# A change to a kernel

A Trainium2 kernel in raw Bass. Each change is traced through the code before it is run; then its result is given, and at the end why.

## The inputs

From the reference program:

~~~python
kernel_name = 'mk_recurrent_d4_jaxref_r8_427dd6'
~~~

The reference program's inputs, by name, type and shape:

~~~text
L0_attn_x: float32 [32, 256, 128]
L0_attn_Wq: float32 [128, 128]
L0_attn_bq: float32 [128]
L0_attn_Wk: float32 [128, 128]
L0_attn_bk: float32 [128]
L0_attn_Wv: float32 [128, 128]
L0_attn_bv: float32 [128]
L0_attn_Wbeta: float32 [128, 16]
L0_attn_bbeta: float32 [16]
L0_attn_Wo: float32 [128, 128]
L0_attn_bo: float32 [128]
L0_ffn_fast_b: float32 [16, 16]
L0_ffn_w_fc: float32 [512, 128]
L0_ffn_w_proj: float32 [128, 512]
L0_ffn_u: float32 [512, 16]
L0_ffn_v: float32 [16, 128]
L0_ffn_gate: float32 []
L1_attn_w_in: float32 [128, 128]
L1_attn_w_out: float32 [128, 128]
L1_attn_w_gate: float32 [128, 128]
L1_attn_b_gate: float32 [128]
L1_attn_log_decay: float32 [64]
L1_attn_frequency: float32 [64]
L1_attn_coupling: float32 [4, 16, 16]
L1_attn_w_mlp1: float32 [512, 128]
L1_attn_b_mlp1: float32 [512]
L1_attn_w_mlp2: float32 [128, 512]
L1_attn_b_mlp2: float32 [128]
L1_attn_ln1_g: float32 [128]
L1_attn_ln1_b: float32 [128]
L1_attn_ln2_g: float32 [128]
L1_attn_ln2_b: float32 [128]
L1_ffn_router_w: float32 [128, 8]
L1_ffn_w1: float32 [8, 128, 512]
L1_ffn_w2: float32 [8, 512, 128]
L1_ffn_bias: float32 [1, 1, 128]
L2_attn_ln1_g: float32 [128]
L2_attn_ln1_b: float32 [128]
L2_attn_in_proj_w: float32 [128, 512]
L2_attn_conv_w: float32 [256, 1, 4]
L2_attn_conv_b: float32 [256]
L2_attn_x_proj_w: float32 [256, 32]
L2_attn_dt_proj_w: float32 [16, 256]
L2_attn_dt_proj_b: float32 [256]
L2_attn_A_log: float32 [256, 16]
L2_attn_D_skip: float32 [256]
L2_attn_out_proj_w: float32 [256, 128]
L2_attn_ln2_g: float32 [128]
L2_attn_ln2_b: float32 [128]
L2_attn_q_w: float32 [128, 128]
L2_attn_k_w: float32 [128, 32]
L2_attn_v_w: float32 [128, 32]
L2_attn_o_w: float32 [128, 128]
L2_attn_ln3_g: float32 [128]
L2_attn_ln3_b: float32 [128]
L2_attn_w1: float32 [128, 512]
L2_attn_w2: float32 [512, 128]
L2_attn_w3: float32 [128, 512]
L2_ffn_W_proj: float32 [128, 128]
L2_ffn_b_proj: float32 [128]
L2_ffn_W_gate: float32 [128, 8]
L2_ffn_W1: float32 [8, 128, 512]
L2_ffn_b1: float32 [8, 512]
L2_ffn_ln1_g: float32 [8, 512]
L2_ffn_ln1_b: float32 [8, 512]
L2_ffn_W2: float32 [8, 512, 128]
L2_ffn_b2: float32 [8, 128]
L2_ffn_ln_g: float32 [128]
L2_ffn_ln_b: float32 [128]
L3_attn_in_proj_w: float32 [512, 128]
L3_attn_in_proj_b: float32 [512]
L3_attn_conv_w: float32 [256, 4]
L3_attn_conv_b: float32 [256]
L3_attn_A_log: float32 [16, 256]
L3_attn_D: float32 [256]
L3_attn_x_proj_w: float32 [96, 256]
L3_attn_dt_proj_w: float32 [256, 64]
L3_attn_dt_proj_b: float32 [256]
L3_attn_out_proj_w: float32 [128, 256]
L3_attn_out_proj_b: float32 [128]
L3_ffn_w_up: float32 [512, 128]
L3_ffn_w_down: float32 [128, 512]
~~~

## The kernel

This version passes the check below. Parts that the changes do not touch are left out, as marked.

~~~python
from contextlib import ExitStack, contextmanager
import concourse.bass as bass
from concourse import mybir
F32 = mybir.dt.float32
BF16 = mybir.dt.bfloat16
ALU = mybir.AluOpType
ACT = mybir.ActivationFunctionType
AX = mybir.AxisListType.X
P = 128
B, T = 32, 256
N = B * T
TILE = 512
NT = N // TILE
U = 4
EPS = 1e-5
@contextmanager
def phase(nc, names):
    stage = nc.next_id()
    sems = [nc.alloc_semaphore(f"{n}_{stage}") for n in names.split()]
    with nc.Block() as block:
        yield (block, *sems)
    nc.clear_and_free_semaphores(sems)
    nc.all_engine_barrier()
class Chain:
    def __init__(self, eng, sem, start=0):
        self.eng, self.sem, self.start, self.n = eng, sem, start, 0
    def then(self, ins):
        ins.then_inc(self.sem, 1)
        self.n += 1
        self.eng.wait_ge(self.sem, self.start + self.n)
# ... lines 31 to 44 stand in the diff
                sp.dma_start(keep, src).then_inc(kept, 16)
# ... lines 46 to 93 stand in the diff
        def _(sp):
            for dst, src in pairs:
                sp.dma_start(dst, src).then_inc(loaded, 16)
            sp.wait_ge(loaded, 16 * len(pairs))
@contextmanager
def weights(nc, groups, name, w):
    src, cols = groups[name]
    with nc.sbuf_tensor(f"w_{name}_{nc.next_id()}", [P, src.shape[1]], F32) as sb:
        load(nc, name + "_loaded", [(sb[:], src)])
        yield {**w, **{k: sb[:, a:b] for k, (a, b) in cols.items()}}
H0, D0 = 16, 8
HL = 4
STEPS = TILE // B
HD = HL * D0
def delta_ffn(nc, w, wfc_t, wproj_t, xn, x_in, x_out):
    HH = HL // 2
    PAIRS = STEPS // 2
    NP = NT * PAIRS
    HALF = 2 * HH * D0
    M = 4
    with ExitStack() as ctx:
        def sb(name, shape):
            return ctx.enter_context(nc.sbuf_tensor("d_" + name, shape, F32))
        proj = ctx.enter_context(nc.psum_tensor("proj", [P, 4, TILE], F32))
        oproj = ctx.enter_context(nc.psum_tensor("oproj", [P, TILE], F32))
        up = ctx.enter_context(nc.psum_tensor("d_up", [P, 2, TILE], F32))
        down = ctx.enter_context(nc.psum_tensor("d_down", [P, TILE], F32))
        fm = sb("fm", [P, 4, TILE])
        tm = sb("tm", [P, 2, 4, TILE])
        sqk = sb("sqk", [P, STEPS * HL, D0])
# ... lines 124 to 143 left out
        (block, projected, evacuated, turned, sqk_ready, norm2, norm1, shifted, rn_ready, parts, m_ready, c_ready, prepared, s_gated,
         stepped, state_ready, sq_ready, o_part, o_turned, o_projected, s_ready, h_ready, relu_ready, r2_ready, y_ready,
         g_ready, mixed, gated, x_in0, x_in1) = ctx.enter_context(phase(
# ... lines 147 to 164 left out
            def out(a):
                pe.wait_ge(o_turned, a + 1)
                if a:
                    pe.wait_ge(s_ready, a)
                nc.tensor.matmul(oproj[:], w["Wo"], o_fm[:], start=True, stop=True).then_inc(o_projected, 1)
# ... lines 170 to 193 left out
        def _(act):
            def evacuate(a):
                if a:
                    act.wait_ge(turned, a)
                for n, name in enumerate(("bq", "bk", "bv", "bbeta")):
                    act.wait_ge(projected, a * 4 + n + 1)
                    nc.scalar.activation(fm[:, n], proj[:, n], ACT.Identity if n < 3 else ACT.Sigmoid,
                                         bias=w[name]).then_inc(evacuated, 1)
# ... lines 202 to 204 left out
            def out(a):
                act.wait_ge(o_projected, a + 1)
                if a >= 2:
                    act.wait_ge(gated, a - 1)
                nc.scalar.activation(s[:, a % 2], oproj[:], ACT.Identity, bias=w["bo"]).then_inc(s_ready, 1)
            def ffn(a):
                for m in range(M):
# ... lines 212 to 217 left out
                    nc.scalar.activation(r2[:, m], r[:, m % 2], ACT.Square).then_inc(r2_ready, 1)
# ... lines 219 to 235 left out
        def _(pool):
# ... lines 237 to 251 left out
            def keys(a):
# ... lines 253 to 261 left out
                first, second = (ap[:, a % 2].rearrange("p n f c -> p (n f) c") for ap in (k2, kb))
                G.tensor_tensor(cross[:].rearrange("p nh d -> p (nh d)"), first[:, :, 0:HH * D0], second[:, :, HH * D0:],
# ... lines 264 to 310 left out
        def _(dve):
# ... lines 312 to 337 left out
            def pair(i, p):
                n = i * PAIRS + p
                old, one, two = state[:, (n + 2) % 3, 1], state[:, n % 3, 0], state[:, n % 3, 1]
# ... lines 341 to 362 left out
                for f in range(2):
                    dve.wait_ge(stepped, n * 10 + f + 9)
                    V.tensor_tensor(two[:, at[f]], one[:, at[f]], outer[:, f, HS:], ALU.add).then_inc(state_ready, 1)
# ... lines 366 to 390 left out
def ternary_weights(nc, w, wfc_t, wproj_t):
    with ExitStack() as ctx:
# ... lines 393 to 399 left out
        pst = ctx.enter_context(nc.psum_tensor("tw_pst", [P, 4, P], F32))
        psl = ctx.enter_context(nc.psum_tensor("tw_psl", [P, TILE], F32))
        block, chain, fc_ready, fc_turned, low1, low1s, low2, fc_done, proj_ready, proj_turned = ctx.enter_context(
            phase(nc, "chain fc_ready fc_turned low1 low1s low2 fc_done proj_ready proj_turned"))
        @block.vector
        def _(dve):
            ch = Chain(dve, chain)
            dve.wait_ge(low1, 1)
            nc.vector.tensor_copy(fbv[:], psl[0:16, 0:P]).then_inc(low1s, 1)
            def rows(src, blocks, cols):
                p, n = (x[:].rearrange("p m c -> p (m c)").rearrange("p (m c) -> p m c", m=blocks)
                           for x in (pos, neg))
                mean, half, nhalf = (sc[:, n, 0:blocks] for n in range(3))
                ch.then(nc.vector.tensor_reduce(mean, src, AX, ALU.add, apply_absolute_value=True))
                ch.then(nc.vector.tensor_scalar(mean, mean, 1.0 / cols, EPS, ALU.mult, ALU.max))
                ch.then(nc.vector.tensor_scalar(half, mean, 0.5, None, ALU.mult))
                ch.then(nc.vector.tensor_scalar(nhalf, mean, -0.5, None, ALU.mult))
                for m in range(blocks):
                    ch.then(nc.vector.tensor_scalar(p[:, m], src[:, m], sc[:, 1, m:m + 1], sc[:, 0, m:m + 1],
# ... lines 419 to 423 left out
            dve.sem_inc(fc_ready, 1)
# ... lines 425 to 430 left out
            dve.sem_inc(proj_ready, 1)
# ... lines 432 to 434 left out
        def _(pe):
# ... lines 436 to 438 left out
            for ready, turned in ((fc_ready, fc_turned), (proj_ready, proj_turned)):
                pe.wait_ge(ready, 1)
                for m in range(4):
                    last = nc.tensor.transpose(pst[:, m], pos[:, m], w["eye"])
                last.then_inc(turned, 1)
# ... lines 444 to 465 left out
def eigen_tables(nc, w, cos_t, sin_t, decay, wa, wb):
    with ExitStack() as ctx:
# ... lines 468 to 472 left out
        block, chain, folded, phase_ready, half_ready, mag_ready = ctx.enter_context(
# ... lines 474 to 479 left out
        def _(dve):
# ... lines 481 to 492 left out
            dve.sem_inc(phase_ready, 1)
# ... lines 494 to 500 left out
        def _(act):
# ... lines 502 to 504 left out
            nc.scalar.activation(hs[:], ph[:], ACT.Sin, scale=0.5).then_inc(half_ready, 1)
def eigen_mixer(nc, w, xnn, xn, x1, cos_t, sin_t, decay, wa, wb):
    G = 2
    with ExitStack() as ctx:
# ... lines 509 to 516 left out
        block, in_ready, beta_used, gate_ready, z_ready, h_ready, chain, done = ctx.enter_context(
# ... lines 518 to 537 left out
        def _(act):
            act.sem_inc(gate_ready, G)
            with act.Fori(0, NT // G) as i:
                for j in range(G):
                    act.wait_ge(in_ready, (i * G + j + 1) * 3)
                    act.wait_ge(done, i * G + j + 1)
                    nc.scalar.activation(gate[:, j], ps_in[:, j, 2], ACT.Sigmoid, bias=w["b_gate"]).then_inc(gate_ready, 1)
        @block.vector
        def _(dve):
            dve.sem_inc(beta_used, G)
            dve.sem_inc(done, G)
            with dve.Fori(0, NT // G) as i:
# ... lines 550 to 567 left out
                for j in range(G):
                    m.need(("y", j))
                    dve.sem_inc(beta_used, 1)
# ... lines 571 to 580 left out
def silu_mlp(nc, tag, w_up, b_up, w_down, b_down, x_in, x1):
    M = 4
    K = U * M
    with ExitStack() as ctx:
# ... lines 585 to 587 left out
        block, up_ready, h_ready, down_ready, done = ctx.enter_context(
            phase(nc, "up_ready h_ready down_ready done"))
# ... lines 590 to 605 left out
        def _(act):
            act.sem_inc(h_ready, 4)
            act.sem_inc(down_ready, 4)
            with act.Fori(0, NT // U) as i:
                for n in range(K):
                    act.wait_ge(up_ready, i * K + n + 1)
                    act.wait_ge(down_ready, i * K + n + 1)
                    nc.scalar.activation(h[:, n % 4], up[:, n % 4], ACT.Silu,
                                         bias=b_up[:, n % M:n % M + 1]).then_inc(h_ready, 1)
        @block.vector
        def _(dve):
            dve.sem_inc(done, 2)
# ... lines 618 to 625 left out
def route(nc, tag, w, router, x_in, topk, capacity, slots, x_slots, weight=None):
    with ExitStack() as ctx:
        def sb(name, shape, dt=F32):
            return ctx.enter_context(nc.sbuf_tensor(tag + name, shape, dt))
        ps_l = ctx.enter_context(nc.psum_tensor(tag + "_psl", [P, NBLK, E8], F32))
# ... lines 631 to 639 left out
        block, logits, chain, exp_in, exp_done, mask_ready, counted, zeroed, filled = ctx.enter_context(
# ... lines 641 to 646 left out
        def _(pe):
            for b in range(NBLK):
                last = nc.tensor.matmul(ps_l[:, b], x_in[:, b * P:(b + 1) * P], router, start=True, stop=True)
            last.then_inc(logits, 1)
# ... lines 651 to 668 left out
        def _(act):
            act.wait_ge(exp_in, 1)
            nc.scalar.activation(sc[:], t1[:], ACT.Exp).then_inc(exp_done, 1)
        @block.vector
        def _(dve):
# ... lines 674 to 678 left out
            dve.sem_inc(exp_in, 1)
# ... lines 680 to 683 left out
            for k in range(topk):
# ... lines 685 to 689 left out
                dve.sem_inc(mask_ready, 1)
# ... lines 691 to 697 left out
                two = (lambda ap: ap.rearrange("p b e -> p (b e)"))
# ... lines 699 to 711 left out
def dispatch(nc, tag, w, x_in, tok, slots, x_slots):
    with ExitStack() as ctx:
        ps = ctx.enter_context(nc.psum_tensor(tag + "_ps", [P, 4, 4, P], F32))
        block, turned, copied, sent = ctx.enter_context(phase(nc, "turned copied sent"))
# ... lines 716 to 718 left out
        def _(pe):
            for b in range(NBLK):
                if b % 4 == 0 and b >= 16:
                    pe.wait_ge(copied, b // 4 - 3)
# ... lines 723 to 726 left out
        def _(dve):
            for g in range(NBLK // 4):
                dve.wait_ge(turned, g + 1)
                nc.vector.tensor_copy(tok[:, g * 4:g * 4 + 4], ps[:, g % 4]).then_inc(copied, 1)
        @block.gpsimd
        def _(pool):
            for b in range(NBLK):
                pool.wait_ge(copied, b // 4 + 1)
# ... lines 735 to 739 left out
def experts_gelu(nc, w1, w2, eye, x_slots, y_slots):
    M = 4
    TPE = x_slots.shape[0] // (E8 * TILE)
    with ExitStack() as ctx:
# ... lines 744 to 803 left out
        def _(act):
            act.sem_inc(gelu_ready, 4)
            act.sem_inc(down_ready, 2)
# ... lines 807 to 813 left out
        def _(dve):
            V = nc.vector
            dve.sem_inc(turned, 4)
# ... lines 817 to 831 left out
def collect_gated(nc, w, y_slots, slots, weight, tok0, tok1, s, x):
    with ExitStack() as ctx:
# ... lines 834 to 857 left out
        def _(act):
            for n in range(NBLK // 4):
# ... lines 860 to 862 left out
                nc.scalar.activation(g[:, n % 2], ps[:, n % 4].rearrange("p b c -> p (b c)"), ACT.Silu,
                                     bias=w["moe_bias"]).then_inc(silu_ready, 1)
# ... lines 865 to 911 left out
DI = 2 * P
NSTATE = 16
# ... lines 914 to 917 left out
SG = 2
# ... lines 919 to 923 left out
def padded_tile(ap, shift=PAD):
# ... lines 925 to 927 left out
def mamba_weights(nc, w, once, l3, hp, wconv, a_neg, diag_y, diag_d, conv_bias, corr):
    with ExitStack() as ctx:
        raw = ctx.enter_context(nc.sbuf_tensor(f"mw{3 if l3 else 2}_raw", [P, TAPS * DI], F32))
        block, chain, a_exp, ready, raw_ready = ctx.enter_context(phase(nc, "chain a_exp ready raw_ready"))
# ... lines 932 to 941 left out
        def _(act):
            nc.scalar.activation(a_neg, w["A_log"], ACT.Exp).then_inc(a_exp, 1)
# ... lines 944 to 974 left out
def mamba(nc, w, once, l3, hp, res, out, bc_d):
    with ExitStack() as ctx:
# ... lines 977 to 1011 left out
        NU = NT * UNITS
# ... lines 1013 to 1101 left out
        def _(act):
            def silu_xs(a, h):
# ... lines 1104 to 1107 left out
                nc.scalar.activation(xs[:, a % 2, h], ps_w[:, h], ACT.Silu, bias=conv_bias[:, h:h + 1]).then_inc(xs_ready, 1)
            def silu_gate(a, h):
# ... lines 1110 to 1112 left out
                nc.scalar.activation(sg[:, a % 2, h], ps_w[:, h], ACT.Silu,
                                     bias=w["in_b"][:, 2 + h:3 + h] if l3 else 0.0).then_inc(sg_ready, 1)
# ... lines 1115 to 1123 left out
            def step_parts(a, h):
# ... lines 1125 to 1127 left out
                nc.scalar.activation(sp[:, h], ps_w[:, h], ACT.Abs, bias=w["dt_b"][:, h:h + 1]).then_inc(abs_ready, 1)
                nc.scalar.activation(lin[:, h], ps_w[:, h], ACT.Relu, bias=w["dt_b"][:, h:h + 1]).then_inc(dt_taken, 1)
            def step_exp(a, h):
                act.wait_ge(abs_ready, 2 * a + h + 1)
                nc.scalar.activation(sp[:, h], sp[:, h], ACT.Exp, scale=-1.0).then_inc(exp_ready, 1)
            def step_log(a, h):
                act.wait_ge(exp_ready, 2 * a + h + 1)
                nc.scalar.activation(sp[:, h], sp[:, h], ACT.Ln, bias=1.0).then_inc(sp_ready, 1)
# ... lines 1136 to 1170 left out
        def _(sync):
            for i in range(NT):
# ... lines 1173 to 1178 left out
                for g in range(GROUPS):
                    n = i * GROUPS + g
                    s = n % RING
                    for at, dst, done in ((g * SG, bsb, b_in), (NSTATE + g * SG, csb, c_in)):
# ... lines 1183 to 1189 left out
                        src = bc_d[i % 2, at:at + SG].rearrange("s t -> (s t)").unsqueeze(0).broadcast_to([P, SG * TILE])
                        sync.dma_start(dst[:, s].rearrange("p s t -> p (s t)"), src).then_inc(done[s], 16)
# ... lines 1192 to 1231 left out
        def _(dve):
# ... lines 1233 to 1239 left out
            def make(q):
# ... lines 1241 to 1246 left out
                V.memset(ps_h[:, q % 2].rearrange("p s (r t) -> p (s r) t", t=T)[:, :, 0:1], 0.0).then_inc(cleared, 1)
# ... lines 1248 to 1298 left out
NH, NKV, DH = 16, 4, 8
QPK = NH // NKV
def attention_inputs(nc, w, h, q_d, k_d, v_all):
    D = 4
    STEPS = NT + 2
    with ExitStack() as ctx:
# ... lines 1305 to 1340 left out
        def _(dve):
            V = nc.vector
            for s in range(STEPS):
                if s < NT:
                    if s >= D:
                        dve.wait_ge(q_split, s - D + 1)
                    for n, name in enumerate(("q_cos", "q_sin")):
                        dve.wait_ge(q_in, s * 2 + n + 1)
                        V.tensor_tensor(rows(prod[:, s % D, n]), rows(ps[:, s % 2, n]),
                                        w[name].unsqueeze(1).broadcast_to([P, RT, T]), ALU.mult).then_inc(q_turned, 1)
                if s < NT and s % 4 == 3:
# ... lines 1352 to 1354 left out
                    for n, name in enumerate(("k_cos", "k_sin")):
                        dve.wait_ge(k_in, a * 2 + n + 1)
                        V.tensor_tensor(rows(kprod[:, n]), rows(ps_k[:, n]),
                                        w[name].unsqueeze(1).broadcast_to([P, RT, T]), ALU.mult).then_inc(k_turned, 1)
# ... lines 1359 to 1424 left out
def attention(nc, w, q_d, k_d, v_all, x):
    BLK = N // P
    PARTS = 9 * DH
    RANK = PARTS + 3
    CU = [(n, g, kb) for n in range(BLK) for kb in range(n % 2 + 1) for g in range(NKV)]
    NU = len(CU)
    first = [min(u for u in range(NU) if CU[u][0] == n) for n in range(BLK)]
    last = [max(u for u in range(NU) if CU[u][0] == n) for n in range(BLK)]
# ... lines 1433 to 1441 left out
    with ExitStack() as ctx:
# ... lines 1443 to 1570 left out
        def _(act):
# ... lines 1572 to 1582 left out
            for u in range(STEPS):
                if u in copy_at:
                    n = copy_at[u]
                    act.wait_ge(v_ready, (last[n] + 1) // NKV)
# ... lines 1587 to 1589 left out
                if u < NU:
# ... lines 1591 to 1593 left out
                    nc.scalar.activation(pt[:, u % 8], ps_c[:, u % 2], ACT.Exp).then_inc(exp_ready, 1)
# ... lines 1595 to 1599 left out
        def _(pool):
            ch = Chain(pool, chain)
            pool.wait_ge(filled, 1)
            def fill(j):
                if j >= 2:
                    pool.wait_ge(v_ready, (last[j * 4 - 5] + 1) // NKV)
# ... lines 1606 to 1623 left out
        def _(sp):
            sp.wait_ge(filled, 2)
            def fetch(j):
                s = j % 2
                if j >= 2:
                    sp.wait_ge(c_ready, last[j * 4 - 5] + 1)
# ... lines 1630 to 1637 left out
            for n in range(BLK):
                slot, col, _row = place(n)
                sp.wait_ge(nm_copied, n + 1)
                if n >= 8:
                    sp.wait_ge(c_ready, last[n - 8] + 1)
# ... lines 1643 to 1686 left out
def gated_mlp(nc, w, h, x):
    M = 4
    K = U * M
    with ExitStack() as ctx:
# ... lines 1691 to 1694 left out
        block, up_ready, silu_ready, gated, down_ready, done = ctx.enter_context(
            phase(nc, "up_ready silu_ready gated down_ready done"))
# ... lines 1697 to 1716 left out
        def _(act):
            act.sem_inc(down_ready, 4)
# ... lines 1719 to 1727 left out
        def _(dve):
            dve.sem_inc(gated, 2)
            dve.sem_inc(done, 2)
# ... lines 1731 to 1746 left out
def project_tokens(nc, w, xn, xf):
    with ExitStack() as ctx:
        ps = ctx.enter_context(nc.psum_tensor("pt_ps", [P, U, TILE], F32))
        block, ready, done = ctx.enter_context(phase(nc, "ready done"))
# ... lines 1751 to 1757 left out
        def _(act):
            act.sem_inc(done, U)
            with act.Fori(0, NT // U) as i:
                for j in range(U):
                    act.wait_ge(ready, i * U + j + 1)
                    nc.scalar.activation(xf[:, tile(i * U + j)], ps[:, j], ACT.Identity, bias=w["b_proj"]).then_inc(done, 1)
def centre_experts(nc, w, w1, b1c):
    with ExitStack() as ctx:
        ps = ctx.enter_context(nc.psum_tensor("ce_ps", [P, E8, 4], F32))
        mean = ctx.enter_context(nc.sbuf_tensor("ce_mean", [P, E8], F32))
        block, chain, ready = ctx.enter_context(phase(nc, "chain ready"))
        @block.tensor
        def _(pe):
            nc.tensor.matmul(ps[:].rearrange("p e m -> p (e m)"), w["mean"], w["b1"], start=True, stop=True).then_inc(ready, 1)
# ... lines 1772 to 1784 left out
def collect(nc, w, y_slots, slots, tok, y):
    with ExitStack() as ctx:
# ... lines 1787 to 1798 left out
        def _(pe):
            for b in range(NBLK):
                if b % 4 == 0:
                    pe.wait_ge(fetched[b // 4], 64)
                if b % 4 == 0 and b >= 16:
                    pe.wait_ge(copied, b // 4 - 3)
# ... lines 1805 to 1808 left out
        def _(dve):
            nc.vector.memset(tok[:].rearrange("p b c -> p (b c)"), 0.0).then_inc(zeroed, 1)
            for g in range(NBLK // 4):
                dve.wait_ge(turned, g + 1)
                nc.vector.tensor_copy(y[:, g * TILE:(g + 1) * TILE], ps[:, g % 4].rearrange("p b c -> p (b c)"))\
                    .then_inc(copied, 1)
def experts_norm(nc, w, w1, b1c, w2, x_slots, y_slots):
    M = 4
    TPE = x_slots.shape[0] // (E8 * TILE)
    with ExitStack() as ctx:
# ... lines 1819 to 1821 left out
        var = ctx.enter_context(nc.psum_tensor("xl_var", [P, TILE], F32))
# ... lines 1823 to 1826 left out
        sq = sb("sq", [P, M, TILE])
        lg = sb("lg", [P, TILE])
        ri = sb("ri", [P, TILE])
# ... lines 1830 to 1832 left out
        (block, turned, xf_ready, up_ready, sq_ready, var_ready, lg_ready, ri_ready, hn_ready, hg_ready,
         down_ready, y_ready, *rings) = ctx.enter_context(phase(
             nc, "turned xf_ready up_ready sq_ready var_ready lg_ready ri_ready hn_ready hg_ready "
# ... lines 1836 to 1840 left out
        def _(sp):
            with sp.Fori(0, TPE) as i:
# ... lines 1843 to 1848 left out
        def _(pool):
            with pool.Fori(0, TPE) as i:
# ... lines 1851 to 1857 left out
        def _(pe):
# ... lines 1859 to 1877 left out
            with pe.Fori(0, TPE) as i:
                turn_tile(i, 0)
                for e in range(E8):
# ... lines 1881 to 1886 left out
                    for m in range(M):
# ... lines 1888 to 1890 left out
                        mm = nc.tensor.matmul(var[:], w["mean"], sq[:, m], start=m == 0, stop=m == M - 1)
                    mm.then_inc(var_ready, 1)
# ... lines 1893 to 1898 left out
        def _(act):
            act.sem_inc(hg_ready, 4)
            act.sem_inc(down_ready, 4)
            with act.Fori(0, TPE) as i:
                for e in range(E8):
                    v = i * E8 + e
                    act.wait_ge(var_ready, v)
                    for m in range(M):
                        n = e * M + m
                        act.wait_ge(up_ready, v * M + m + 1)
                        nc.scalar.activation(sq[:, m], up[:, m], ACT.Square, bias=b1c[:, n:n + 1]).then_inc(sq_ready, 1)
                    act.wait_ge(var_ready, v + 1)
                    nc.scalar.activation(lg[:], var[:], ACT.Ln, scale=0.25, bias=w["eps_col"]).then_inc(lg_ready, 1)
                    act.wait_ge(lg_ready, v + 1)
                    act.wait_ge(hn_ready, v * M + 4)
                    nc.scalar.activation(ri[:], lg[:], ACT.Exp, scale=-0.5).then_inc(ri_ready, 1)
                    for m in range(M):
# ... lines 1916 to 1918 left out
                        nc.scalar.activation(hg[:, m], hn[:, m], ACT.Gelu, scale=w["eg"][:, n:n + 1],
                                             bias=w["eb"][:, n:n + 1]).then_inc(hg_ready, 1)
        @block.vector
        def _(dve):
            V = nc.vector
            dve.sem_inc(hn_ready, 4)
            dve.sem_inc(turned, 4)
# ... lines 1926 to 1938 left out
            with dve.Fori(0, TPE) as i:
                copy_x(i, 0)
                for e in range(E8):
# ... lines 1942 to 1944 left out
                    dve.wait_ge(ri_ready, v + 1)
                    for m in range(M):
                        n = e * M + m
                        dve.wait_ge(hg_ready, v * M + m + 1)
                        V.scalar_tensor_tensor(out=hn[:, m], in0=up[:, m], scalar=b1c[:, n:n + 1], in1=ri[:],
# ... lines 1950 to 1953 left out
def gate_with(nc, tag, x_old, s, g_old, x, x_out=None):
    with ExitStack() as ctx:
# ... lines 1956 to 1958 left out
        block, silu_ready, chain, done, stored, *ins = ctx.enter_context(phase(nc, "silu_ready chain done stored " + names))
        @block.sync
        def _(sp):
            with sp.Fori(0, NT // U) as i:
# ... lines 1963 to 1966 left out
        if x_out is not None:
            @block.gpsimd
            def _(pool):
                with pool.Fori(0, NT // U) as i:
# ... lines 1971 to 1975 left out
        def _(act):
            with act.Fori(0, NT // U) as i:
# ... lines 1978 to 1981 left out
        def _(dve):
            dve.sem_inc(done, U)
            with dve.Fori(0, NT // U) as i:
                for j in range(U):
                    ch = Chain(dve, chain, i * U + j)
# ... lines 1987 to 1990 left out
def layer2(nc, w0, groups, r0, r1, x_d, g_d, x_slots, y_slots, q_d, k_d, bc_d):
    x, xn = r0[:, 0:N], r1[:, 0:N]
    layernorm(nc, "ln2", x, xn, w0, keep=x_d)
    with ExitStack() as ctx:
# ... lines 1995 to 2012 left out
    with weights(nc, groups, "attention2", w0) as w:
        layernorm(nc, "ln2b", xn, h, w, w["ln2_g"], w["ln2_b"])
        with ExitStack() as ctx:
# ... lines 2016 to 2021 left out
def ternary(nc, tag, w, pairs):
    with ExitStack() as ctx:
# ... lines 2024 to 2027 left out
        block, chain, summed, averaged = ctx.enter_context(phase(nc, "chain summed averaged"))
        @block.tensor
        def _(pe):
            pe.wait_ge(summed, 1)
            nc.tensor.matmul(ps[:], w["mean"], ab[:], start=True, stop=True).then_inc(averaged, 1)
        @block.vector
        def _(dve):
            V = nc.vector
            ch = Chain(dve, chain)
            for n, (src, dst) in enumerate(pairs):
                ch.then(V.tensor_reduce(ab[:, n:n + 1], src, AX, ALU.add, apply_absolute_value=True))
            dve.sem_inc(summed, 1)
# ... lines 2040 to 2042 left out
            for n, (src, dst) in enumerate(pairs):
                ch.then(V.tensor_scalar(neg[:], src, th[:, 1, n:n + 1], None, ALU.is_lt))
                ch.then(V.scalar_tensor_tensor(out=dst, in0=src, scalar=th[:, 0, n:n + 1], in1=neg[:],
                                               op0=ALU.is_gt, op1=ALU.subtract))
def ffn3(nc, w, w_up, w_down, xn, g):
    M = 4
    with ExitStack() as ctx:
# ... lines 2050 to 2060 left out
        (block, sqx_ready, msx_ready, rms_ready, eps_ready, rin_ready, up_ready, hs_ready, h_ready, sqh_ready, down_ready,
         msh_ready, done) = ctx.enter_context(phase(
# ... lines 2063 to 2065 left out
        def _(pe):
            with pe.Fori(0, NT // 2) as ii:
                for j in range(2):
                    pe.wait_ge(sqx_ready, ii * 2 + j + 1)
                    pe.wait_ge(rms_ready, ii * 4)
                    nc.tensor.matmul(ms[:, j], w["mean"], sqx[:, j], start=True, stop=True).then_inc(msx_ready, 1)
                for j in range(2):
# ... lines 2073 to 2084 left out
                    for m in range(M):
                        pe.wait_ge(sqh_ready, i * M + m + 1)
                        mm = nc.tensor.matmul(ms[:, 2], w["mean"], sqh[:, m], start=m == 0, stop=m == M - 1)
                    mm.then_inc(msh_ready, 1)
        @block.scalar
        def _(act):
            with act.Fori(0, NT // 2) as ii:
                for j in range(2):
                    act.wait_ge(msx_ready, ii * 2)
                    nc.scalar.activation(sqx[:, j], xn[:, tile(ii * 2 + j)], ACT.Square).then_inc(sqx_ready, 1)
# ... lines 2095 to 2098 left out
                for j in range(2):
# ... lines 2100 to 2105 left out
                    for m in range(M):
                        act.wait_ge(h_ready, i * M + m + 1)
                        nc.scalar.activation(sqh[:, m], h[:, m], ACT.Square).then_inc(sqh_ready, 1)
                    act.wait_ge(msh_ready, i + 1)
                    nc.scalar.activation(rms[:, 2 + j], ms[:, 2], ACT.Sqrt, scale=0.25).then_inc(rms_ready, 1)
        @block.vector
        def _(dve):
            V = nc.vector
            dve.sem_inc(hs_ready, 2)
            dve.sem_inc(done, 2)
            with dve.Fori(0, NT // 2) as ii:
# ... lines 2117 to 2130 left out
                    i = ii * 2 + j
                    inverse(2 + j)
                    dve.wait_ge(down_ready, (i + 1) * M)
                    V.tensor_tensor(g[:, tile(i)], down[:, j], rin[:, 2 + j], ALU.mult).then_inc(done, 1)
def copy_padded(nc, src, dst):
    with phase(nc, "copied") as (block, copied):
        @block.vector
        def _(dve):
            for i in range(4):
                at = slice(i * B // 4, (i + 1) * B // 4)
                nc.vector.tensor_copy(padded(dst)[:, at, PAD:], src.rearrange("p (b t) -> p b t", t=T)[:, at])\
                    .then_inc(copied, 1)
            dve.wait_ge(copied, 4)
def layer3(nc, w0, groups, r0, r1, x_d, g_d, x_out, bc_d):
    x, xn = r0[:, 0:N], r1[:, 0:N]
    layernorm(nc, "ln3", x, xn, w0, keep=x_d)
    with ExitStack() as ctx:
        w = ctx.enter_context(weights(nc, groups, "ffn3", w0))
        w_up = ctx.enter_context(nc.sbuf_tensor("l3_up", [P, 512], F32))
        w_down = ctx.enter_context(nc.sbuf_tensor("l3_down", [P, 4, P], F32))
        ternary(nc, "t3", w, [(w["w_upT"], w_up[:]), (w["w_downT"], w_down[:].rearrange("p m c -> p (m c)"))])
        ffn3(nc, w, w_up, w_down, xn, x)
        load(nc, "g_kept", [(g_d, x)])
    copy_padded(nc, xn, r0)
    with weights(nc, groups, "mamba3", w0) as w:
        mamba(nc, w, groups["once3"][0], True, r0, None, xn, bc_d)
    gate_with(nc, "gw3", x_d, xn, g_d, x, x_out)
def common_pieces(np):
    return {
# ... lines 2160 to 2165 stand in the diff
    def padded_heads(m):
        out = np.zeros((m.shape[0], 4, 32), np.float32)
        out[:, :, 0:HL] = m.reshape(m.shape[0], 4, HL)
        return out.reshape(m.shape[0], P)
    return {
        "Wq": a["L0_attn_Wq"], "Wk": a["L0_attn_Wk"], "Wv": a["L0_attn_Wv"],
        "Wbeta": padded_heads(a["L0_attn_Wbeta"]), "Wo": a["L0_attn_Wo"],
        "bq": a["L0_attn_bq"][:, None], "bk": a["L0_attn_bk"][:, None], "bv": a["L0_attn_bv"][:, None],
        "bbeta": padded_heads(a["L0_attn_bbeta"][None]).T, "bo": a["L0_attn_bo"][:, None],
        "w_fc": a["L0_ffn_w_fc"].reshape(4, P, P).transpose(1, 0, 2).reshape(P, 512),
        "w_proj": a["L0_ffn_w_proj"], "uT": a["L0_ffn_u"].T, "v": a["L0_ffn_v"],
        "fast_bT": a["L0_ffn_fast_b"].T, "gate": np.full((P, 1), a["L0_ffn_gate"], np.float32),
    }
def routing_pieces(np):
    return {
        "tri": np.triu(np.ones((P, P), np.float32)),
        "ones": np.ones((P, P), np.float32),
        "iota8": np.tile(np.arange(-E8, 0, dtype=np.float32), (P, 1)),
    }
def layer1_pieces(np, a):
    K2 = 2 * KEIG
    swap = np.r_[KEIG:K2, 0:KEIG]
    couple = np.zeros((2, 4, 16, 2, 4, 16), np.float32)
    for r in range(2):
        for h in range(4):
            couple[r, h, :, r, h, :] = a["L1_attn_coupling"][h]
    couple = couple.reshape(K2, K2)
    inner = np.ones((P, TILE), np.float32)
    inner[:, 0::CH] = 0.0
    w_in = a["L1_attn_w_in"].T
    col = lambda v: v.reshape(-1, P).T
    return {
        "w_inT": w_in, "w_inT_sw": w_in[:, swap], "w_gateT": a["L1_attn_w_gate"].T, "b_gate": col(a["L1_attn_b_gate"]),
        "w_outT": a["L1_attn_w_out"].T, "couple": couple, "couple_sw": couple[:, swap],
        "frequency": np.tile(a["L1_attn_frequency"], 2)[:, None], "log_decay": np.tile(a["L1_attn_log_decay"], 2)[:, None],
        "steps": np.tile(np.arange(CH, dtype=np.float32), (P, 1)), "inner": inner,
        "sign": np.repeat(np.array([-1.0, 1.0], np.float32), KEIG)[:, None],
        "ln1_g": col(a["L1_attn_ln1_g"]), "ln1_b": col(a["L1_attn_ln1_b"]),
        "ln2_g": col(a["L1_attn_ln2_g"]), "ln2_b": col(a["L1_attn_ln2_b"]),
        "w_mlp1T": a["L1_attn_w_mlp1"].T, "b_mlp1": col(a["L1_attn_b_mlp1"]),
        "w_mlp2T": a["L1_attn_w_mlp2"].T.reshape(4, P, P).transpose(1, 0, 2).reshape(P, 512),
        "b_mlp2": col(a["L1_attn_b_mlp2"]),
    }
def expert_pieces(w1, w2):
    return {"w1": w1.transpose(1, 0, 2).reshape(P, E8 * 512),
            "w2": w2.reshape(E8, 4, P, P).transpose(2, 0, 1, 3).reshape(P, E8 * 512)}
def mamba_pieces(np, a, tag, l3):
    halves = lambda m: m.reshape(2, P, -1).transpose(1, 0, 2).reshape(P, -1)
    get = lambda name: a[f"{tag}_{name}"]
    conv = get("conv_w").reshape(DI, TAPS)
    if l3:
        in_w, xp, dt_w, out_w, a_log, d = (get("in_proj_w").T, get("x_proj_w").T, get("dt_proj_w").T,
                                           get("out_proj_w").T, get("A_log").T, get("D"))
# ... lines 2219 to 2222 left out
    spread = np.zeros((DI, 4, 2 * NSTATE), np.float32)
    spread[:, [0, 2, 3]] = bc[:, None]
    out = {
        "in_w": in_w, "conv_b": halves(get("conv_b")),
        "xp_bc": halves(spread.reshape(DI, P)), "dt_w": dt_w, "dt_b": halves(get("dt_proj_b")),
        "A_log": halves(a_log), "D": halves(d), "out_w": halves(out_w),
    }
    once = {"conv_rows": np.tile(conv.T.reshape(1, TAPS * DI), (P, 1))}
    if l3:
        out.update({"xp_low": halves(low), "in_b": get("in_proj_b").reshape(4, P).T, "conv_cols": halves(conv),
                    "out_b": get("out_proj_b")[:, None]})
    return out, once
def layer2_pieces(np, a):
    get = lambda name: a["L2_attn_" + name]
    inv = 1.0 / 10000.0 ** (np.arange(0, DH, 2, dtype=np.float32) / DH)
    emb = np.arange(T, dtype=np.float32)[:, None] * np.concatenate([inv, inv])[None].astype(np.float32)
    sign = np.where(np.arange(DH) < DH // 2, -1.0, 1.0)
    cos, sin = np.cos(emb).T, np.sin(emb).T * sign[:, None]
    heads = lambda m: np.tile(m, (NH, 1)).astype(np.float32)
    rot = np.arange(P).reshape(-1, 2, DH // 2)[:, ::-1].reshape(P)
    swap = np.concatenate([np.arange(DH // 2, DH), np.arange(DH // 2)])
    k_w = get("k_w")
    k_rot = k_w.reshape(P, NKV, DH)[:, :, swap].reshape(P, NKV * DH)
    def quarters(m):
        out = np.zeros((P, 4, 4, NKV * DH), np.float32)
        for j in range(4):
            out[:, j, j] = m
        return out.reshape(P, 4 * P)
    col = lambda v: v.reshape(-1, P).T
    scale = 1.0 / np.sqrt(np.float32(DH))
    return {
# ... lines 2254 to 2256 left out
        "q_cos": heads(cos * scale), "q_sin": heads(sin * scale), "k_cos": heads(cos), "k_sin": heads(sin),
        "causal": np.where(np.tril(np.ones((P, P), bool)), 0.0, -1e9).astype(np.float32),
        "gm_w1": get("w1"), "gm_w3": get("w3"), "gm_w2": get("w2").reshape(4, P, P).transpose(1, 0, 2).reshape(P, 512),
    }
def experts2_pieces(np, a):
    moe = lambda name: a["L2_ffn_" + name]
    col = lambda v: v.reshape(-1, P).T
    experts = lambda m: m.reshape(E8 * 4, P).T
    return {
        "W_proj": moe("W_proj"), "b_proj": col(moe("b_proj")), "W_gate": moe("W_gate"), "b1": experts(moe("b1")),
        "eg": experts(moe("ln1_g")), "eb": experts(moe("ln1_b")), "eb2": np.tile(moe("b2").reshape(1, E8 * P), (P, 1)),
        "moe_g": col(moe("ln_g")), "moe_b": col(moe("ln_b")),
    }
def layer3_pieces(np, a):
    return {"w_upT": a["L3_ffn_w_up"].T,
            "w_downT": a["L3_ffn_w_down"].T.reshape(4, P, P).transpose(1, 0, 2).reshape(P, 512)}
def pack(np, pieces):
    cols, at, n = {}, [], 0
    for name, piece in pieces.items():
        cols[name] = (n, n + piece.shape[1])
        n += piece.shape[1]
        full = np.zeros((P, piece.shape[1]), np.float32)
        full[0:piece.shape[0]] = piece
        at.append(full)
    return np.ascontiguousarray(np.concatenate(at, axis=1)), cols
def groups_of(np, a):
    col = lambda v: v.reshape(-1, P).T
# ... lines 2284 to 2286 left out
    experts1 = {"router": a["L1_ffn_router_w"], "moe_bias": a["L1_ffn_bias"].reshape(P, 1),
# ... lines 2288 to 2292 left out
def build(nc, groups, x_in, x_out, x_d, g_d, x_slots, y_slots, q_d, k_d, bc_d, layers=(0, 1, 2, 3)):
    with ExitStack() as ctx:
# ... lines 2295 to 2301 left out
        if 1 in layers:
            with nc.sbuf_tensor("s1", [P, N], F32) as s1:
# ... lines 2304 to 2310 left out
def kernel(**inputs):
# ... lines 2312 to 2317 left out
    for name, pieces in groups_of(np, a).items():
        arrays["in_" + name], cols = pack(np, pieces)
        groups[name] = (nc.dram_tensor("in_" + name, arrays["in_" + name].shape, F32, kind="ExternalInput").ap(), cols)
    arrays["in_x"] = np.ascontiguousarray(a["L0_attn_x"].transpose(2, 1, 0).reshape(P, N))
    x_in = nc.dram_tensor("in_x", (P, N), F32, kind="ExternalInput").ap()
# ... lines 2323 to 2329 left out
    bc_d = nc.dram_tensor("bc_rows", (2, 2 * NSTATE, TILE), F32).ap()
    build(nc, groups, x_in, x_out, x_d, g_d, x_slots, y_slots, q_d, k_d, bc_d)
    r = run_bass_kernel_spmd(nc, [arrays], core_ids=[0])
    return np.ascontiguousarray(r.results[0]["out_x"].reshape(P, B, T).transpose(1, 2, 0))
~~~

## The check

Each version is built for the chip and then run in the instruction-level simulator with its race detector on. The run must end, and the outputs must be finite and agree with the reference within bounds. A version can fail by a data race, a semaphore race, a deadlock, NaN or inf, wrong values, a read of memory that it has not written, or a refusal by the build. The simulator fills memory that was never written with NaN and refuses most reads of bytes that still belong to an earlier tile. The race detector takes semaphore waits and drains, with what follows from them, as order. Queue order serves between TensorE's matmuls and transposes, except in the row-tile case below; on another engine it does not order a compute instruction's write after an earlier compute instruction's read, whatever the distance. It also counts as data races, when nothing orders them, two engines on one PSUM bank and 32-partition quadrant, reads included; two matmuls from different row tiles of one tiling mode into one bank and quadrant; and two Pool instructions in which different Q7 cores both read or both write the same 16 partitions, the cores being counted from each operand's start partition. A wait on an engine's compute instruction covers its earlier compute instructions. Most reads of SBUF or PSUM bytes last written under another tensor's name are refused, padding included.

## Change 1, to the kernel above

~~~diff
--- before.py
+++ after.py
@@ -31,14 +31,22 @@
 def tile(i):
     return bass.ds(i * TILE, TILE)
 def layernorm(nc, tag, src, dst, const, gain=None, shift=None, keep=None):
-    with ExitStack() as ctx:
-        cen = ctx.enter_context(nc.psum_tensor(tag + "_cen", [P, U, TILE], F32))
-        var = ctx.enter_context(nc.psum_tensor(tag + "_var", [P, 2, TILE], F32))
-        sq = ctx.enter_context(nc.sbuf_tensor(tag + "_sq", [P, 2, TILE], F32))
-        lg = ctx.enter_context(nc.sbuf_tensor(tag + "_lg", [P, 2, TILE], F32))
+    Q = 4
+    C = 32
+    with ExitStack() as ctx:
+        cen = ctx.enter_context(nc.psum_tensor(tag + "_cen", [P, Q, TILE], F32))
+        var = ctx.enter_context(nc.psum_tensor(tag + "_var", [P, TILE], F32))
+        spread = ctx.enter_context(nc.psum_tensor(tag + "_spread", [P, 3, TILE], F32))
+        sq = ctx.enter_context(nc.sbuf_tensor(tag + "_sq", [P, 2 * Q, TILE], F32))
+        lg = ctx.enter_context(nc.sbuf_tensor(tag + "_lg", [P, TILE], F32))
         ri = ctx.enter_context(nc.sbuf_tensor(tag + "_ri", [P, 2, TILE], F32))
-        block, centred, squared, var_ready, log_ready, ri_ready, chain, normed, kept = ctx.enter_context(
-            phase(nc, "centred squared var_ready log_ready ri_ready chain normed kept"))
+        block, centred, squared, copied, var_ready, log_ready, ri_ready, spread_ready, scaled, normed, kept = ctx.enter_context(
+            phase(nc, "centred squared copied var_ready log_ready ri_ready spread_ready scaled normed kept"))
+        NG = NT // Q
+        def out(n):
+            return dst(n) if callable(dst) else dst[:, tile(n)]
+        def two(ap):
+            return ap.rearrange("p (r t) -> p r t", t=T) if callable(dst) else ap
         if keep is not None:
             @block.sync
             def _(sp):
@@ -46,48 +54,80 @@
                 sp.wait_ge(kept, 16)
         @block.tensor
         def _(pe):
-            with pe.Fori(0, NT // U) as i:
-                for g in range(0, U, 2):
-                    for j in (g, g + 1):
-                        pe.wait_ge(normed, i * U + j + 1)
-                        nc.tensor.matmul(cen[:, j], const["centre"], src[:, tile(i * U + j)],
-                                         start=True, stop=True).then_inc(centred, 1)
-                    for j in (g, g + 1):
-                        pe.wait_ge(squared, i * U + j + 1)
-                        pe.wait_ge(log_ready, i * U + j + 1)
-                        nc.tensor.matmul(var[:, j % 2], const["mean"], sq[:, j % 2],
-                                         start=True, stop=True).then_inc(var_ready, 1)
+            def centre(g):
+                for n in range(g * Q, (g + 1) * Q):
+                    if n >= Q:
+                        pe.wait_ge(squared, n - Q + 1)
+                        pe.wait_ge(copied, n - Q + 1)
+                    nc.tensor.matmul(cen[:, n % Q], const["centre"], src[:, tile(n)], start=True, stop=True).then_inc(centred, 1)
+            def variance(g):
+                if g:
+                    pe.wait_ge(log_ready, g)
+                for j in range(Q):
+                    n = g * Q + j
+                    pe.wait_ge(squared, n + 1)
+                    nc.tensor.matmul(var[j * C:(j + 1) * C], const["mean"][:, 0:C], sq[:, n % (2 * Q)],
+                                     start=True, stop=True).then_inc(var_ready, 1)
+            def broadcast(g):
+                pe.wait_ge(ri_ready, g + 1)
+                for j in range(Q):
+                    n = g * Q + j
+                    if n >= 3:
+                        pe.wait_ge(scaled, n - 2)
+                    nc.tensor.matmul(spread[:, n % 3], const["first"][j * C:(j + 1) * C], ri[j * C:(j + 1) * C, g % 2],
+                                     start=True, stop=True).then_inc(spread_ready, 1)
+            centre(0)
+            centre(1)
+            for g in range(NG):
+                variance(g)
+                if g + 2 < NG:
+                    centre(g + 2)
+                broadcast(g)
         @block.scalar
         def _(act):
-            act.sem_inc(log_ready, 2)
-            with act.Fori(0, NT // U) as i:
-                for g in range(0, U, 2):
-                    for j in (g, g + 1):
-                        act.wait_ge(centred, i * U + j + 1)
-                        act.wait_ge(log_ready, i * U + j + 1)
-                        nc.scalar.activation(sq[:, j % 2], cen[:, j], ACT.Square).then_inc(squared, 1)
-                    for j in (g, g + 1):
-                        act.wait_ge(var_ready, i * U + j + 1)
-                        nc.scalar.activation(lg[:, j % 2], var[:, j % 2], ACT.Ln,
-                                             bias=const["eps_col"]).then_inc(log_ready, 1)
-                    for j in (g, g + 1):
-                        act.wait_ge(log_ready, i * U + j + 3)
-                        act.wait_ge(normed, i * U + j + U - 1)
-                        nc.scalar.activation(ri[:, j % 2], lg[:, j % 2], ACT.Exp, scale=-0.5).then_inc(ri_ready, 1)
+            def square(g):
+                for n in range(g * Q, (g + 1) * Q):
+                    act.wait_ge(centred, n + 1)
+                    if n >= 2 * Q:
+                        act.wait_ge(var_ready, (g - 1) * Q)
+                    nc.scalar.activation(sq[:, n % (2 * Q)], cen[:, n % Q], ACT.Square).then_inc(squared, 1)
+            square(0)
+            for g in range(NG):
+                if g + 1 < NG:
+                    square(g + 1)
+                act.wait_ge(var_ready, (g + 1) * Q)
+                nc.scalar.activation(lg[:], var[:], ACT.Ln, bias=const["eps_col"]).then_inc(log_ready, 1)
+                act.wait_ge(log_ready, g + 1)
+                if g >= 2:
+                    act.wait_ge(spread_ready, (g - 1) * Q)
+                nc.scalar.activation(ri[:, g % 2], lg[:], ACT.Exp, scale=-0.5).then_inc(ri_ready, 1)
         @block.vector
         def _(dve):
-            dve.sem_inc(normed, U)
-            with dve.Fori(0, NT // U) as i:
-                ch = Chain(dve, chain, i * U)
-                for j in range(U):
-                    dve.wait_ge(ri_ready, i * U + j + 1)
-                    out = dst(i * U + j) if callable(dst) else dst[:, tile(i * U + j)]
-                    two = (lambda ap: ap.rearrange("p (r t) -> p r t", t=T)) if callable(dst) else (lambda ap: ap)
-                    last = nc.vector.tensor_tensor(out, two(cen[:, j]), two(ri[:, j % 2]), ALU.mult)
-                    if gain is not None:
-                        ch.then(last)
-                        last = nc.vector.tensor_scalar(out, out, gain, shift, ALU.mult, ALU.add)
-                    last.then_inc(normed, 1)
+            def keep_centred(g):
+                for n in range(g * Q, (g + 1) * Q):
+                    dve.wait_ge(centred, n + 1)
+                    if gain is None:
+                        nc.vector.tensor_copy(out(n), two(cen[:, n % Q])).then_inc(copied, 1)
+                    else:
+                        nc.vector.tensor_scalar(out(n), two(cen[:, n % Q]), gain, None, ALU.mult).then_inc(copied, 1)
+            def scale(n):
+                dve.wait_ge(spread_ready, n + 1)
+                dve.wait_ge(copied, n + 1)
+                nc.vector.tensor_tensor(out(n), out(n), two(spread[:, n % 3]), ALU.mult).then_inc(scaled, 1)
+            def move(n):
+                dve.wait_ge(scaled, n + 1)
+                nc.vector.tensor_scalar(out(n), out(n), shift, None, ALU.add).then_inc(normed, 1)
+            keep_centred(0)
+            keep_centred(1)
+            for g in range(NG):
+                if g + 2 < NG:
+                    keep_centred(g + 2)
+                for n in range(g * Q, (g + 1) * Q):
+                    scale(n)
+                    if gain is not None and n:
+                        move(n - 1)
+            if gain is not None:
+                move(NT - 1)
 def load(nc, name, pairs):
     with phase(nc, name) as (block, loaded):
         @block.sync
@@ -2160,6 +2200,7 @@
         "eye": np.eye(P, dtype=np.float32),
         "centre": (np.eye(P) - 1.0 / P).astype(np.float32),
         "mean": np.full((P, P), 1.0 / P, np.float32),
+        "first": np.repeat(np.arange(P) % 32 == 0, P).reshape(P, P).astype(np.float32),
         "eps_col": np.full((P, 1), EPS, np.float32),
     }
 def layer0_pieces(np, a):
~~~

### Trace

1. The diff, hunk by hunk.
 - Allocation in `layernorm`: `cen` stays at 4 banks. `var` shrinks from 2 banks to 1, and `spread` is new with 3 banks. `sq` grows from 2 to 8 tiles, `lg` shrinks to 1 tile, and `ri` stays at 2.
 - Semaphores: `copied`, `spread_ready` and `scaled` are new, and `chain` goes. `NG = NT // Q = 4`. The helpers `out` and `two` are new.
 - PE: `Fori` becomes unrolled `centre`, `variance` and `broadcast`. `variance` uses column tiles of 32 and `broadcast` uses row tiles of 32.
 - ACT: `square` runs one group ahead, with one `Ln` and one `Exp` per group of four tiles.
 - DVE: `keep_centred`, `scale` and `move` replace the single multiply and its optional gain step.
 - Host: a `"first"` table in the common pieces.

2. PSUM and SBUF space. `cen` takes 4 banks, `var` 1 and `spread` 3, so 8 of 8 banks are used. Other PSUM tensors shown belong to their own function's `ExitStack`. SBUF growth is 6 × 2 KiB − 2 KiB + 512 B, about 10.5 KiB per partition during the phase. The whole total cannot be formed from the printed lines.

3. New operand `"first"`. `np.repeat(np.arange(P) % 32 == 0, P).reshape(P, P)` makes rows 0, 32, 64 and 96 all ones and the rest zero. `const["first"][j*C:(j+1)*C]` is [32, 128] and `ri[j*C:(j+1)*C, g % 2]` is [32, 512], both starting at partition 32j. The product copies row 32j of `ri` to 128 partitions. The other 31 rows are multiplied by zero. Are they finite? `const["mean"][:, 0:C]` fills all 32 partitions of each quadrant of `var`, so `Ln` and `Exp` produce finite values there. The table is loaded with the common pieces, beside `"centre"` and `"mean"`. Values are sound.

4. `variance` into one bank from four column tiles. Outputs start at partitions 0, 32, 64 and 96, each of M = 32. The `first_mm` clearing is per bank and written quadrant, so tile j leaves the other quadrants alone. No two row tiles are involved, as K is 128 each time. The writes are legal.

5. `broadcast` uses four row tiles. Could two of them meet in one bank? n = 0, 1, 2 write banks 0, 1, 2. n = 3 writes bank 0 after `pe.wait_ge(scaled, n - 2)`, that is `scaled` ≥ 1. `scale(0)` had itself waited for `spread_ready` ≥ 1, so matmul 0 is complete and DVE's read is done. For n = 15 the wait is `scaled` ≥ 13, which covers `scale(12)`, the last user of bank 0. Closed by that wait.

6. `var` and `lg` reuse. `Ln(g)` waits for `var_ready` ≥ 4(g+1), so all quadrants have landed. `variance(g)` waits `log_ready` ≥ g before overwriting. `Ln(1)` overwrites `lg`, which `Exp(0)` read on the same engine, and ACT queue order alone does not order that write after the read. PE runs `broadcast(0)`, which waits `ri_ready` ≥ 1, before `variance(1)`, and `Ln(1)` waits for `var_ready` ≥ 8. The `Exp(0)` read therefore precedes the `Ln(1)` write through PE. The same holds at g = 3.

7. `sq` and `ri` slots. `square(2)` (n = 8..11) reuses slots 0..3 and waits `var_ready` ≥ (2−1)·4 = 4, which covers the matmuls that read those slots. `square(3)` waits ≥ 8 for slots 4..7. `Exp(2)` rewrites `ri[:, 0]` after `spread_ready` ≥ 4, so `broadcast(0)` has finished reading. Both rings are guarded.

8. `cen` banks against the next writer. `centre(1)`, n = 4, writes bank 0 after `squared` ≥ 1 and `copied` ≥ 1, so both readers of tile 0 are done. n = 15 waits for 12 of each. PE is ordered against both readers.

9. `cen` banks between the two readers. Are ACT and DVE ordered against each other? ACT does `act.wait_ge(centred, n + 1)` and then `nc.scalar.activation(sq[:, n % (2 * Q)], cen[:, n % Q], ACT.Square)`. DVE does `dve.wait_ge(centred, n + 1)` and then `nc.vector.tensor_copy(out(n), two(cen[:, n % Q]))`, or the `tensor_scalar` with `gain`.
 For n = 0, both wait only for `centred` ≥ 1 and both read bank 0 on all four quadrants. `square(0)` has no wait on `copied`, and `keep_centred(0)` has no wait on `squared`. Nothing else precedes either of them on its queue.
 For n = 4, PE waited for `squared` ≥ 1 and `copied` ≥ 1 before the matmul. That orders tile 0's reads, not tile 4's two reads against each other.
 For n = 9 (bank 1), ACT adds only `var_ready` ≥ 4, which says nothing about DVE's read of tile 9. For n = 15, ACT waits `centred` ≥ 16 and `var_ready` ≥ 8, and DVE waits `centred` ≥ 16; the pair is again unordered.
 In the removed code DVE waited for `ri_ready` before reading `cen[:, j]`. That wait came after ACT's `Square` of the tile through `var_ready` and `Ln`, so it kept the readers apart.
 The Trainium skill's PSUM page says two engines on the same bank and quadrant collide, a ScalarE read with a VectorE read included, and that colliding reads mostly return wrong data. The check counts such a pair as a data race. The suspicion stands from the first tile.

10. DVE chain on `out(n)`. `scale(n)` waits `copied` ≥ n+1 and `move(n)` waits `scaled` ≥ n+1, so each read of `out(n)` follows its write by a semaphore. The arithmetic (cen·gain)·ri + shift matches the former cen·ri·gain + shift.

11. Deadlock, first trips. `centre(1)` needs `squared` and `copied` up to 4, given by `square(0)` and `keep_centred(0)`. `centre(2)` needs 8 of each, given by `square(1)`, which precedes `Ln(0)`, and by `keep_centred(1)`. `broadcast(0)` at n = 3 needs `scaled` ≥ 1. DVE reaches `scale(0)` after `keep_centred(2)`, whose matmuls PE issued before `broadcast(0)`. At g = 2 and 3 no further `centre` is issued, and the counts end at 16. No cycle appears.

12. Weighing. Values, ring reuse, row tiles and progress all close. One fault remains: the unordered ACT and DVE reads of one `cen` bank, present in every tile of every call to `layernorm`. No semaphore path exists to hide it, so it does not depend on the schedule. The forecast is a data race reported as a PSUM bank conflict between `Square` and the copy out of `cen`.

Verdict before the run: it fails with a data race (chance of passing: 4 in 100).

### Result

The version failed with a data race.

~~~text
PsumBankConflict: PSUM bank conflict (core 0): Activation READ(ln0_cen) and the earlier DVE READ(ln0_cen) both use PSUM bank 0, partitions 0-31, and nothing orders them: the earlier instruction is DVE instruction #1 and engine Activation is only synchronized with DVE instructions through #0.
Prior Instruction I-287 : DVE TensorCopy wait:S[centred_112]>=1 out=[dt.float32@r1_set:[[8288, 128], [1, 512]]] in=[dt.float32@ln0_cen_set:[[2048, 128], [1, 512]]]  update:S[copied_112]++1
Current Instruction I-227 : ACT Activation wait:S[centred_112]>=1 out=[dt.float32@ln0_sq_set:[[4096, 128], [1, 512]]] in=[dt.float32@ln0_cen_set:[[2048, 128], [1, 512]], 0, 1, 0] func=ActivationFunctionType.Square  update:S[squared_112]++1
~~~

## Trying a fix

Step 9 found this fault: `Square` (I-227) and `TensorCopy` (I-287) both wait only for `centred_112` >= 1 and read `ln0_cen` bank 0. A repair must order the two readers; making `keep_centred` wait for `squared` does so for every tile, with or without `gain`.

~~~diff
--- before.py
+++ after.py
@@ -106,5 +106,5 @@
             def keep_centred(g):
                 for n in range(g * Q, (g + 1) * Q):
-                    dve.wait_ge(centred, n + 1)
+                    dve.wait_ge(squared, n + 1)
                     if gain is None:
                         nc.vector.tensor_copy(out(n), two(cen[:, n % Q])).then_inc(copied, 1)
~~~

`squared` >= n + 1 puts the copy after `Square`, and thereby after the matmul. The new risk is a cycle: `keep_centred(2)` now needs `square(2)`, which follows `Exp(0)` and needs `centre(2)`. PE issues `centre(2)` before `broadcast(0)`, and `Exp(0)` needs only `variance(0)`, so it closes. `keep_centred(3)` likewise needs only `variance(1)` and `centre(3)`. A hidden second fault in the tiled matmuls or the SBUF total remains possible. Chance of passing: 85 in 100.

The patched version passed the check.

The run confirms the cure in the simulator (the patched version was not run on a chip). It gives up DVE's read of a tile before its `Square`; a wait on `copied` in `square`, in place of this one, would order the pair the other way. Two statements in the forecast are too narrow: "`Exp(0)` needs only `variance(0)`" omits `square(1)` and so `centre(1)`; `variance(1)` follows `broadcast(0)`, so `keep_centred(3)` also rests on `scaled` ≥ 1.

## Why change 1 failed

The check counts two engines on one PSUM bank and quadrant as a race when nothing orders them, reads included; the Trainium skill's PSUM page says such reads collide when they come at the same time. Before the change, DVE's wait on `ri_ready` reached back through `log_ready` and `var_ready` to the `Square`. On a chip overlapping reads are harmed: the page measured this pairing raising `PSUM_COLLISION`, with mostly wrong data for the readers.

The trace in hindsight. Step 9 decided it. Step 2 could not total SBUF because the other allocations are not printed; the build went through. Step 3's loading of `"first"` with the common pieces rests partly on left-out lines. The patched version keeps the column tiles, the row tiles with the `spread` ring, the `lg` reuse, the `sq` and `ri` rings, the waits on `out(n)` and the `first` table, so its pass bears out steps 3 to 7 and 10 in the simulator. Step 11's order gains one link, each copy behind the `Square` of its tile, and the run came to its end. No second fault showed.

To carry over. When a change adds or moves an access to a PSUM bank and quadrant that another engine also uses, look for semaphore waits that order the two accesses, directly or through other engines, even where both are reads. A shared wait on the producer and a later wait by the next writer do not by themselves order two readers.
